# A change to a kernel

A Trainium2 kernel in Tile for eight cores. Each change is traced through the code before it is run; then its result is given, and at the end why.

## The inputs

From the reference program:

~~~python
kernel_name = 'mk_adj_resnorm_d4_adj_r2_2b5698'
~~~

The reference program's inputs, by name, type and shape, before any split over the cores:

~~~text
x: bfloat16 [2048, 64]
adj: bfloat16 [2048, 2048]
L0_gnn_theta: bfloat16 [2]
L0_gnn_W: bfloat16 [64, 64]
L0_gnn_b: bfloat16 [64]
L1_gnn_t: bfloat16 [1]
L2_gnn_W: bfloat16 [128, 64]
L2_gnn_b: bfloat16 [64]
L3_gnn_weight: bfloat16 [64, 64]
~~~

## The kernel

This version passes the check below.

~~~python
from concourse import mybir
import concourse.bass as bass
F32 = mybir.dt.float32
BF = mybir.dt.bfloat16
F16 = mybir.dt.float16
U32 = mybir.dt.uint32
AF = mybir.ActivationFunctionType
ALU = mybir.AluOpType
ET = mybir.EngineType
X = mybir.AxisListType.X
EPS = 1e-5
HALVES = ((0, 64), (64, 128))
def input_shard_spec():
    return {}
def group_slots(eng, pid):
    g = pid // 2
    h1, h0 = g // 2, g % 2
    return [eng.snap(e) for e in (g, h1 * 2 + (1 - h0), (1 - h1) * 2 + h0, (1 - h1) * 2 + (1 - h0))]
def kernel(tc, ins, outs):
    nc = tc.nc
    with tc.sbuf_pool(name="sb", bufs=1) as sb, tc.psum_pool(name="pm", bufs=1) as pm, tc.psum_pool(
        name="px", bufs=2
    ) as px, tc.manual_schedule(engines={ET.PE, ET.DVE, ET.Activation, ET.Pool, ET.SP}):
        _body(tc, nc, ins, outs, sb, pm, px)
def _body(tc, nc, ins, outs, sb, pm, px):
    adj, x, out = ins["adj"], ins["x"], outs[0]
    V, S, G, T = nc.vector, nc.scalar, nc.gpsimd, nc.tensor
    cdr = nc.dram_tensor("cdr", [2, 2048], F32)
    tbl = nc.dram_tensor("tbl", [2048, 256], F16)
    def tl(shape, dt, name):
        return sb.tile(shape, dt, name=name)
    pv = nc.vector.partition_id()
    vg = group_slots(nc.vector, pv)
    vr = [nc.vector.snap(e * 2) for e in vg]
    vown = [nc.vector.snap(pv % 2 * 2 + t) for t in range(2)]
    vsib = [nc.vector.snap(2 - pv % 2 * 2 + t) for t in range(2)]
    wr = tl([64, 3, 64], BF, "wr")
    w0 = tl([64, 64], BF, "w0")
    xo = tl([128, 2, 64], BF, "xo")
    th = tl([128, 2], BF, "th")
    S.dma_start(out=th[:], in_=ins["L0_gnn_theta"][:].unsqueeze(0).broadcast_to([128, 2]))
    S.dma_start(out=wr[:, 2, :], in_=ins["L3_gnn_weight"][:, :])
    ones = tl([128, 128], F32, "ones")
    G.memset(ones[:], 1.0)
    idf = tl([128, 128], F32, "idf")
    G.affine_select(out=idf[:], in_=ones[:], compare_op=ALU.is_equal, fill=0.0, base=0, pattern=[[-1, 128]], channel_multiplier=1)
    G.dma_start(out=wr[:, 0:2, :], in_=ins["L2_gnn_W"][:, :].rearrange("(h k) f -> k h f", k=64))
    G.dma_start(out=w0[:], in_=ins["L0_gnn_W"][:, :])
    gz = tl([128, 8], U32, "gz")
    for i in range(8):
        G.memset(gz[:, i : i + 1], 256 * i)
    e1 = tl([128, 1], F32, "e1")
    G.memset(e1[:], EPS)
    E = tl([128, 2, 128, 4], F16, "E")
    G.memset(E[:], 0.0)
    bb0 = tl([128, 64], BF, "bb0")
    bb2 = tl([128, 64], BF, "bb2")
    zb = tl([128, 512], BF, "zb")
    V.memset(zb[:], 0.0)
    idb = tl([128, 128], BF, "idb")
    V.tensor_copy(idb[:], idf[:])
    idh = tl([128, 128], F16, "idh")
    V.tensor_copy(idh[:], idf[:])
    xg = tl([128, 4], U32, "xg")
    for i in range(4):
        V.tensor_copy(xg[:, i : i + 1], gz[:, bass.ds(vr[i], 1)])
    cen = tl([64, 64], F16, "cen")
    V.tensor_scalar(cen[:], idf[0:64, 0:64], -1.0 / 64, None, op0=ALU.add)
    wcat = tl([64, 256], F16, "wcat")
    V.tensor_copy(wcat[:, 0:64], idf[0:64, 0:64])
    ps = nc.sync.partition_id()
    sg = group_slots(nc.sync, ps)
    sown = nc.sync.snap(ps % 2 * 2)
    ssib = nc.sync.snap(2 - ps % 2 * 2)
    adv = adj[:, :].rearrange("(a q) c -> a q c", q=4)
    Ao = [tl([128, 2, 512], BF, f"Ao{c}") for c in range(4)]
    As = [tl([128, 2, 512], BF, f"As{c}") for c in range(4)]
    Ag = [tl([128, 12, 512], BF, f"Ag{c}") for c in range(4)]
    def load(dst, g, q, n, c):
        nc.sync.dma_start(out=dst, in_=adv[bass.ds(sg[g] * 128, 128), q if n == 4 else bass.ds(q, n), bass.ds(sg[c] * 512, 512)])
    def load_rows(c, g, q, n):
        k = 4 * (g - 1) + q
        load(Ag[c][:, k : k + n, :], g, slice(0, 4) if n == 4 else q, n, c)
    def gate(dst):
        G.memset(dst, 0.0)
    for c in range(4):
        load(Ao[c][:], 0, sown, 2, c)
    nc.sync.dma_start(out=xo[:], in_=x[:, :].rearrange("(a q) f -> a q f", q=4)[bass.ds(sg[0] * 128, 128), bass.ds(sown, 2), :])
    load(As[0][:], 0, ssib, 2, 0)
    for q in range(3):
        load_rows(0, 1, q, 1)
    dall = tl([128, 8, 2], F32, "dall")
    vall = tl([128, 8, 2], F32, "vall")
    call = tl([128, 8, 2], F32, "call")
    Yall = [tl([128, 8, 64], F16, f"Yall{t}") for t in range(2)]
    Y3all = [tl([128, 8, 64], F16, f"Y3all{t}") for t in range(2)]
    oall = tl([128, 8, 2, 64], BF, "oall")
    shared = [dall[:], vall[:], call[:], tbl[:, :], Yall[0][:], Yall[1][:], Y3all[0][:], Y3all[1][:], oall[:]]
    with tc.collective(replica_groups=[list(range(8))], shared_outs=shared, sems=10) as cc:
        def bcast(i, dst, src, pat):
            cc.remote_dma_broadcast_einops(dst[:], src[:], remote_sem=cc.sems[i], repeat=pat)
            cc.wait_inc(cc.sems[i], 16, acquire=[dst[:]])
        tg = tl([128, 2], F32, "tg")
        S.activation(tg[:], th[:], AF.Sigmoid)
        t0i = tl([128, 1, 128], F32, "t0i")
        S.activation(t0i[:, 0, :], idf[:], AF.Copy, scale=tg[:, 0:1])
        warm = tl([128, 1], F32, "warm")
        S.activation(warm[:], e1[:], AF.Abs_reciprocal_sqrt)
        def fill(n, nm):
            pf = pm.tile([128, 512], F32, name=nm)
            for _ in range(n):
                T.matmul(pf[:], lhsT=zb[:, 0:128], rhs=zb[:], start=True, stop=True, skip_group_check=True)
        AT = [tl([128, 4, 256], BF, f"AT{g}") for g in range(4)]
        rs = tl([128, 2, 4], F32, "rs")
        junks = [tl([128, 512], BF, f"junk{i}") for i in range(4)]
        wc = tl([64, 256], F16, "wc")
        w0c = tl([64, 256], F16, "w0c")
        w3t = tl([64, 64], F16, "w3t")
        xT = tl([64, 2, 128], BF, "xT")
        tm = tl([128, 2, 256], F16, "tm")
        fill(4, "pm00")
        pz = pm.tile([64, 64], BF, name="pm10")
        T.transpose(pz[:], wr[:, 2, :], idb[0:64, 0:64])
        fill(1, "pm00")
        V.tensor_copy(wcat[:, 64:128], wr[:, 1, :])
        V.tensor_copy(wcat[:, 128:192], wr[:, 0, :])
        V.tensor_copy(w3t[:], pz[:])
        p1 = pm.tile([64, 64], F32, name="pm01")
        T.matmul(p1[:], lhsT=w3t[:], rhs=cen[:], start=True, stop=True)
        dmine = tl([128, 2], F32, "dmine")
        for g in range(4):
            pool, nm = (px, "px") if g < 2 else (pm, f"pm2{g % 2}")
            pt = pool.tile([128, 4, 2, 128], BF, name=nm)
            for q in range(4):
                for it in range(2):
                    T.transpose(pt[:, q, it, :], Ao[g][:, it, q::4], idb[:])
            for t in range(2):
                V.tensor_scalar(junks[2 * (g % 2) + t][:], Ao[g][:, t, :], 1.0, None, op0=ALU.mult, op1=ALU.add, accum_out=rs[:, t, g : g + 1])
            if g == 0:
                V.tensor_copy(wcat[:, 192:256], p1[:])
            if g == 3:
                V.tensor_reduce(dmine[:], rs[:], axis=X, op=ALU.add)
                bcast(0, dall, dmine, "R p f -> S p R f")
                gate(Ag[0][:, 3, 0:1])
                load_rows(0, 1, 3, 1)
                for gg in (2, 3):
                    for q2 in range(4):
                        load_rows(0, gg, q2, 1)
                load(As[1][:], 0, ssib, 2, 1)
                load_rows(1, 1, 0, 2)
            S.copy(AT[g][:], pt[:].rearrange("p a b c -> p a (b c)"))
            if g == 1:
                p1 = pm.tile([64, 256], F32, name="pm11")
                T.matmul(p1[:], lhsT=cen[:], rhs=wcat[:], start=True, stop=True)
                S.copy(wc[:], p1[:])
        Bo = tl([128, 2, 256], F16, "Bo")
        B = tl([128, 14, 256], F16, "B")
        rdo = tl([128, 2], F32, "rdo")
        V.reciprocal(rdo[:], dmine[:])
        rto = tl([128, 2], F32, "rto")
        for t in range(2):
            u = 1 - t
            V.tensor_scalar(Bo[:, t : t + 1, 128 * u : 128 * u + 128], AT[0][:, bass.ds(vown[t], 1), 128 * u : 128 * u + 128], rdo[:, t : t + 1], tg[:, 1:2], op0=ALU.mult, op1=ALU.mult)
        p3 = px.tile([64, 2, 128], BF, name="px")
        for t in range(2):
            T.transpose(p3[:, t, :], xo[:, t, :], idb[:])
        fill(3, "pm00")
        P = [[None, None] for _ in range(4)]
        for c in range(3):
            for t in range(2):
                P[c][t] = pm.tile([128, 512], F32, name=f"pm{c}{t}")
        def rows(c, kt, c0=0, c1=512):
            return As[c][:, kt, c0:c1] if kt < 2 else Ag[c][:, kt - 2, c0:c1]
        def own(c, ts=((0, 1), (1, 0), (0, 0), (1, 1))):
            for kt, t in ts:
                T.matmul(P[c][t][:], lhsT=Bo[:, kt, 128 * t : 128 * t + 128], rhs=Ao[c][:, kt, :], start=kt != t, stop=False, skip_group_check=True)
        def chunk(c, ts, k0, k1=14):
            for kt in range(k0, k1):
                for t in ts:
                    T.matmul(P[c][t][:], lhsT=B[:, kt, 128 * t : 128 * t + 128], rhs=rows(c, kt), start=False, stop=kt == 13, skip_group_check=True)
        for c in range(3):
            own(c, ((0, 1), (1, 0)))
        p2 = px.tile([64, 256], F32, name="px")
        T.matmul(p2[:], lhsT=w0[:], rhs=wc[:], start=True, stop=True)
        ri = tl([128, 16], F32, "ri")
        drel = tl([128, 16], F32, "drel")
        for i in range(4):
            V.tensor_copy(drel[:, 4 * i : 4 * i + 4], dall[:, bass.ds(vr[i], 2), :].rearrange("p s t -> p (s t)"))
        V.reciprocal(ri[:], drel[:])
        dinv = tl([128, 16], F32, "dinv")
        S.activation(dinv[:], drel[:], AF.Abs_reciprocal_sqrt)
        rdt = tl([128, 16], F32, "rdt")
        V.tensor_scalar(rdt[:], ri[:], tg[:, 1:2], None, op0=ALU.mult)
        def mkb_act(k0, k1):
            for kt in range(k0, k1):
                S.activation(B[:, kt, :], AT[(kt + 2) // 4][:, (kt + 2) % 4, :], AF.Copy, scale=rdt[:, kt + 2 : kt + 3])
        def mkb(k0, k1):
            for kt in range(k0, k1):
                V.tensor_scalar(B[:, kt, :], AT[(kt + 2) // 4][:, (kt + 2) % 4, :], rdt[:, kt + 2 : kt + 3], None, op0=ALU.mult)
        def rel(src, name):
            r = tl([128, 16], F32, name)
            for i in range(4):
                V.tensor_copy(r[:, 4 * i : 4 * i + 4], src[:, bass.ds(vr[i], 2), :].rearrange("p s t -> p (s t)"))
            return r
        def hilo(src, name):
            hl = tl([128, 2, 16], BF, name)
            V.tensor_copy(hl[:, 0, :], src)
            V.tensor_tensor(hl[:, 1, :], src, hl[:, 0, :], op=ALU.subtract)
            return hl
        def matvec(hl, name):
            p = px.tile([128, 2, 2], F32, name="px")
            for kt in range(16):
                for t in range(2):
                    T.matmul(p[:, t, :], lhsT=AT[kt // 4][:, kt % 4, 128 * t : 128 * t + 128], rhs=hl[:, :, kt], start=(kt == 0 and t == 0), stop=(kt == 15), skip_group_check=True)
            r = tl([128, 2], F32, name)
            V.tensor_reduce(r[:], p[:], axis=X, op=ALU.add)
            return r
        V.tensor_scalar(rto[:], rdo[:], tg[:, 1:2], None, op0=ALU.mult)
        dhl = hilo(dinv[:], "dhl")
        for t in range(2):
            V.scalar_tensor_tensor(Bo[:, t : t + 1, 128 * t : 128 * t + 128], AT[0][:, bass.ds(vown[t], 1), 128 * t : 128 * t + 128], rto[:, t : t + 1], t0i[:], op0=ALU.mult, op1=ALU.add)
        rsb = tl([128, 2], F32, "rsb")
        V.tensor_copy(rsb[:], rdt[:, bass.ds(vsib[0], 2)])
        for t in range(2):
            V.tensor_scalar(B[:, t : t + 1, :], AT[0][:, bass.ds(vsib[t], 1), :], rsb[:, t : t + 1], None, op0=ALU.mult)
        q1 = matvec(dhl, "q1")
        mkb(2, 4)
        vm = tl([128, 2], F32, "vm")
        V.tensor_tensor(vm[:], q1[:], rdo[:], op=ALU.mult)
        bcast(1, vall, vm, "R p f -> S p R f")
        gate(Ag[1][:, 2, 0:1])
        G.dma_start(out=bb0[:], in_=ins["L0_gnn_b"][:].unsqueeze(0).broadcast_to([128, 64]))
        G.dma_start(out=bb2[:], in_=ins["L2_gnn_b"][:].unsqueeze(0).broadcast_to([128, 64]))
        for gg, q in ((1, 2), (2, 0), (2, 2)):
            load_rows(1, gg, q, 2)
        for c in range(3):
            own(c, ((0, 0), (1, 1)))
        mkb_act(10, 14)
        S.copy(xT[:], p3[:])
        S.copy(w0c[:], p2[:])
        mkb(4, 10)
        dg = tl([128, 2, 128], F16, "dg")
        for t in range(2):
            V.tensor_copy(E[:, t, :, bass.ds(vown[t], 1)], idb[:].unsqueeze(2))
        for t in range(2):
            S.activation(dg[:, t, :], idf[:], AF.Copy, scale=dmine[:, t : t + 1])
        chunk(0, (0, 1), 0, 3)
        dio = tl([128, 2], F32, "dio")
        S.activation(dio[:], dmine[:], AF.Abs_reciprocal_sqrt)
        z1 = tl([128, 2], F32, "z1")
        V.tensor_scalar(z1[:], q1[:], tg[:, 0:1], None, op0=ALU.mult)
        vhl = hilo(rel(vall, "vrel")[:], "vhl")
        q2 = matvec(vhl, "q2")
        z2 = tl([128, 2], F32, "z2")
        V.scalar_tensor_tensor(z2[:], q2[:], tg[:, 1:2], z1[:], op0=ALU.mult, op1=ALU.add)
        z3 = tl([128, 2], F32, "z3")
        V.tensor_tensor(z3[:], z2[:], dio[:], op=ALU.mult)
        z4 = tl([128, 2], F32, "z4")
        V.scalar_tensor_tensor(z4[:], z3[:], 1.0, dmine[:], op0=ALU.add, op1=ALU.mult)
        ic = tl([128, 2], F32, "ic")
        cm = tl([128, 2], F32, "cm")
        S.activation(cm[:], z4[:], AF.Abs_reciprocal_sqrt)
        bcast(2, call, cm, "R p f -> S p R f")
        gate(Ag[1][:, 8, 0:1])
        for q in (0, 2):
            load_rows(1, 3, q, 2)
        nc.sync.dma_start(out=cdr[0, :].rearrange("(r p t) -> p r t", p=128, t=2), in_=call[:])
        nc.sync.dma_start(out=cdr[1, :].rearrange("(g p q) -> p g q", p=128, q=4), in_=call[:].rearrange("p (g s) t -> p g (s t)", s=2))
        cb = [tl([128, 512], F32, f"cb{c}") for c in range(4)]
        load(As[2][:], 0, ssib, 2, 2)
        for gg in range(1, 3):
            load_rows(2, gg, 0, 4)
        for c in range(4):
            h = c // 3
            nc.sync.dma_start(out=cb[c][:], in_=cdr[h : h + 1, bass.ds(sg[c] * 512, 512)].broadcast_to([128, 512]))
        load_rows(2, 3, 0, 4)
        load(As[3][:], 0, ssib, 2, 3)
        for gg in range(1, 4):
            load_rows(3, gg, 0, 4)
        V.reciprocal(ic[:], cm[:])
        chunk(0, (0, 1), 3)
        for t in range(2):
            T.matmul(P[0][t][:], lhsT=dg[:, t, :], rhs=E[:, t, :, :].rearrange("p a b -> p (a b)"), start=False, stop=True, skip_group_check=True)
        p4 = px.tile([128, 2, 256], F32, name="px")
        for t in range(2):
            T.matmul(p4[:, t, :], lhsT=xT[:, t, :], rhs=w0c[:], start=True, stop=True)
        S.copy(tm[:], p4[:])
        tall = tbl[:, :].rearrange("(r p t) f -> p r t f", p=128, t=2)
        inc = cc.remote_dma_broadcast_einops(tall, tm[:], remote_sem=cc.sems[3], repeat="R p t f -> S p R t f")
        cc.wait_inc(cc.sems[3], inc, acquire=[tall])
        th3 = tl([128, 4, 256], F16, "th3")
        nc.sync.dma_start(out=th3[:].rearrange("p (s t) f -> p s (t f)", s=2), in_=tbl[:, :].rearrange("(r p t) f -> p r (t f)", p=128, t=2)[:, bass.ds(sg[3] * 2, 2), :])
        ATa = tl([128, 8, 2, 256], BF, "ATa")
        for i in range(4):
            V.tensor_copy(ATa[:, bass.ds(vr[i], 2), :, :], AT[i][:].rearrange("p (s t) i -> p s t i", s=2))
        xb = tl([128, 2, 64], F32, "xb")
        V.tensor_tensor(xb[:], xo[:], bb0[:].unsqueeze(1).broadcast_to([128, 2, 64]), op=ALU.add)
        xi0 = tl([128, 2, 64], F16, "xi0")
        for t in range(2):
            V.tensor_scalar(xi0[:, t, :], xb[:, t, :], ic[:, t : t + 1], None, op0=ALU.mult)
        chunk(1, (0, 1), 0)
        p5 = px.tile([64, 2, 128], F16, name="px")
        for t in range(2):
            T.transpose(p5[:, t, :], xi0[:, t, :], idh[:])
        xiT = tl([64, 2, 128], F16, "xiT")
        S.copy(xiT[:], p5[:])
        eb = tl([128, 2], F32, "eb")
        V.tensor_scalar(eb[:], z4[:], EPS * EPS / 0.81, None, op0=ALU.mult)
        dgr = tl([128, 2], F32, "dgr")
        V.tensor_scalar(dgr[:], dmine[:], 1.0, 1.0, op0=ALU.add, op1=ALU.max)
        fl = tl([128, 2], F32, "fl")
        V.tensor_tensor(fl[:], dgr[:], dgr[:], op=ALU.mult)
        V.tensor_scalar(fl[:], fl[:], 1e-24, None, op0=ALU.mult)
        W = [tl([128, 2048], F32, f"W{t}") for t in range(2)]
        cv = [tl([128, 24], F32, f"cv{t}") for t in range(2)]
        ev = [tl([128, 24], F32, f"ev{t}") for t in range(2)]
        Gt = [tl([128, 4, 256], F16, f"G{t}") for t in range(2)]
        v8 = [tl([128, 8], F32, f"v8{t}") for t in range(2)]
        xi = [tl([128, 8], U32, f"xi{t}") for t in range(2)]
        xr = [tl([128, 8], U32, f"xr{t}") for t in range(2)]
        def scaled(c, t):
            V.tensor_tensor(
                W[t][:, 512 * c : 512 * c + 512].rearrange("p (s k t) -> p s k t", s=2, t=2),
                P[c][t][:].rearrange("p (k s t) -> p s k t", s=2, t=2),
                cb[c][:].rearrange("p (s k t) -> p s k t", s=2, t=2),
                op=ALU.mult,
            )
        def topk(c, t):
            V.max(cv[t][:, 8 * c : 8 * c + 8], W[t][:, 512 * c : 512 * c + 512])
        def early(t):
            V.max(v8[t][:], cv[t][:])
            V.max_index(xr[t][:], v8[t][:], W[t][:, 0:1536])
            V.tensor_tensor(xi[t][:, 0:4], xr[t][:, 0:4], xg[:, 0:1].broadcast_to([128, 4]), op=ALU.bitwise_xor)
            V.tensor_copy(ev[t][:, 0:4], v8[t][:, 0:4])
            for m in range(4):
                G.indirect_dma_start(out=Gt[t][:, m, :], out_offset=None, in_=tbl[:, :], in_offset=bass.IndirectOffsetOnAxis(ap=xi[t][:, m : m + 1], axis=0))
        for c in (0, 1):
            for t in range(2):
                scaled(c, t)
            for t in range(2):
                topk(c, t)
        for t in range(2):
            chunk(2, (t,), 0)
            scaled(2, t)
            topk(2, t)
            early(t)
        PIECES = (((0, 256), (256, 256)), ((0, 384), (384, 128)))
        Q = [[pm.tile([128, n], F32, name=f"pm{h}{t}") for h, (o, n) in enumerate(PIECES[t])] for t in range(2)]
        x2 = tl([128, 2, 64], F32, "x2")
        ztd = tl([128, 2, 64], F32, "ztd")
        x23 = tl([128, 2, 64], F32, "x23")
        Y = [tl([128, 64], F16, f"Y{t}") for t in range(2)]
        sx = tl([128, 2], F32, "sx")
        junkf = [tl([128, 64], F32, f"junkf{i}") for i in range(4)]
        rr = [tl([128, 1], F32, f"rr{t}") for t in range(2)]
        def half(t, h, k0=0, k1=16):
            o, n = PIECES[t][h]
            for kt in range(k0, min(k1, 2)):
                T.matmul(Q[t][h][:], lhsT=Bo[:, kt, 128 * t : 128 * t + 128], rhs=Ao[3][:, kt, o : o + n], start=kt == 0, stop=False, skip_group_check=True)
            for kt in range(max(k0 - 2, 0), k1 - 2):
                T.matmul(Q[t][h][:], lhsT=B[:, kt, 128 * t : 128 * t + 128], rhs=rows(3, kt, o, o + n), start=False, stop=(kt == 13), skip_group_check=True)
        def cand(t, h):
            o, n = PIECES[t][h]
            V.tensor_tensor(W[t][:, 1536 + o : 1536 + o + n], Q[t][h][:], cb[3][:, o : o + n], op=ALU.mult)
            V.max(ev[t][:, 4 + 8 * h : 12 + 8 * h], W[t][:, 1536 + o : 1536 + o + n])
        pu = [None, None]
        def l0pre(t):
            pu[t] = pm.tile([128, 256], F32, name=f"pm2{t}")
            T.matmul(pu[t][:], lhsT=xiT[:, t, :], rhs=wc[:], start=True, stop=False)
        def l0a(t, eng):
            f8 = sb.tile([128, 8], F32, name=f"f8{t}")
            V.max(f8[:], ev[t][:, 0:20])
            thr = f8[:, 3:4]
            we = sb.tile([128, 4], F32, name=f"we{t}")
            if eng is V:
                V.scalar_tensor_tensor(we[:], ev[t][:, 0:4], thr, ev[t][:, 0:4], op0=ALU.is_ge, op1=ALU.mult)
            else:
                G.tensor_scalar(we[:], ev[t][:, 0:4], thr, None, op0=ALU.is_ge)
                G.tensor_tensor(we[:], we[:], ev[t][:, 0:4], op=ALU.mult)
            M = sb.tile([128, 512], F16, name=f"M{t}")
            for h in range(2):
                w = W[t][:, 1536 + 256 * h : 1792 + 256 * h]
                V.scalar_tensor_tensor(M[:, 256 * h : 256 * h + 256], w, thr, w, op0=ALU.is_ge, op1=ALU.mult)
            dw = sb.tile([128, 4, 128], F16, name=f"dw{t}")
            for m in range(4):
                S.activation(dw[:, m, :], idh[:], AF.Copy, scale=we[:, m : m + 1])
            return M, dw
        def l0t(t, M, copy):
            pt = px.tile([128, 4, 128], F16, name="px")
            for k in range(4):
                T.transpose(pt[:, k, :], M[:, k::4], idh[:])
            MT = sb.tile([128, 4, 128], F16, name=f"MT{t}")
            copy(MT[:, 0:2, :], pt[:, 0:2, :])
            copy(MT[:, 2:4, :], pt[:, 2:4, :])
            return MT
        def l0pe(t, MT, dw):
            for m in range(4):
                T.matmul(pu[t][:], lhsT=dw[:, m, :], rhs=Gt[t][:, m, :], start=False, stop=False)
            for k in range(4):
                T.matmul(pu[t][:], lhsT=MT[:, k, :], rhs=th3[:, k, :], start=False, stop=(k == 3))
        def l0b(t):
            u = pu[t]
            ss = sb.tile([128, 1], F32, name=f"ss{t}")
            ja = sb.tile([128, 64], F32, name=f"ja{t}")
            S.activation(ja[:], u[:, 0:64], AF.Square, scale=((0.81 + EPS) / 64 / 0.81) ** 0.5, accum_out=ss[:])
            S.activation(rr[t][:], ss[:], AF.Abs_reciprocal_sqrt, bias=eb[:, t : t + 1])
            V.tensor_scalar(Y[t][:], u[:, 64:128], rr[t][:], None, op0=ALU.mult)
            bcast(4 + t, Yall[t], Y[t], "R p f -> S p R f")
        def l0z(t):
            u = pu[t]
            V.scalar_tensor_tensor(ztd[:, t, :], u[:, 128:192], rr[t][:], bb2[:], op0=ALU.mult, op1=ALU.add)
            V.scalar_tensor_tensor(ztd[:, t, :], ztd[:, t, :], dgr[:, t : t + 1], Y[t][:], op0=ALU.mult, op1=ALU.add)
            V.tensor_copy(zh[:, t, 0, :], ztd[:, t, :])
            V.tensor_tensor(zh[:, t, 1, :], ztd[:, t, :], zh[:, t, 0, :], op=ALU.subtract)
        def l0x(t):
            u = pu[t]
            S.activation(x2[:, t, :], u[:, 0:64], AF.Copy, scale=rr[t][:])
            S.activation(x23[:, t, :], u[:, 192:256], AF.Copy, scale=rr[t][:])
            S.activation(junkf[t][:], x2[:, t, :], AF.Square, scale=0.125, accum_out=sx[:, t : t + 1])
        zh = tl([128, 2, 2, 64], BF, "zh")
        for h in range(2):
            half(0, h)
            cand(0, h)
        M0, dw0 = l0a(0, V)
        half(1, 0, 0, 12)
        MT0 = l0t(0, M0, S.copy)
        half(1, 0, 12)
        l0pre(0)
        cand(1, 0)
        half(1, 1)
        l0pre(1)
        cand(1, 1)
        l0pe(0, MT0, dw0)
        M1, dw1 = l0a(1, G)
        fill(2, "pm00")
        MT1 = l0t(1, M1, V.tensor_copy)
        l0b(0)
        l0pe(1, MT1, dw1)
        l0z(0)
        l0b(1)
        l0z(1)
        l0x(0)
        l0x(1)
        pa = pm.tile([128, 2, 64], F32, name="pm10")
        def agg(p, t, k, rhs, first, last):
            T.matmul(p[:, t, :], lhsT=ATa[:, k // 2, k % 2, 128 * t : 128 * t + 128], rhs=rhs, start=first, stop=last, skip_group_check=True)
        for r in range(8):
            for t in range(2):
                agg(pa, t, 2 * r, Yall[0][:, r, :], r + t == 0, False)
        fill(3, "pm00")
        for t in range(2):
            for r in range(8):
                agg(pa, t, 2 * r + 1, Yall[1][:, r, :], False, False)
        for h in range(2):
            T.matmul(pa[:], lhsT=idb[:], rhs=zh[:, :, h, :], start=False, stop=h == 1, skip_group_check=True)
        q = tl([128, 2, 64], F16, "q")
        qa = tl([128, 2], F32, "qa")
        qb = tl([128, 2], F32, "qb")
        qc = tl([128, 2], F32, "qc")
        sxe = tl([128, 2], F32, "sxe")
        V.tensor_scalar(sxe[:], sx[:], EPS, None, op0=ALU.add)
        for t in range(2):
            V.tensor_scalar(q[:, t, :], pa[:, t, :], 0.0, 0.0, op0=ALU.max, op1=ALU.add, accum_out=qc[:, t : t + 1])
        k1 = tl([128, 2], F32, "k1")
        V.scalar_tensor_tensor(k1[:], qc[:], 1.0 / 4096, qc[:], op0=ALU.mult, op1=ALU.mult)
        for t in range(2):
            V.scalar_tensor_tensor(junkf[t][:], q[:, t, :], 1.0, q[:, t, :], op0=ALU.mult, op1=ALU.mult, accum_out=qa[:, t : t + 1])
        pq = px.tile([64, 2, 128], F16, name="px")
        for t in range(2):
            T.transpose(pq[:, t, :], q[:, t, :], idh[:])
        qT = tl([64, 2, 128], F16, "qT")
        S.copy(qT[:], pq[:])
        pw = px.tile([128, 2, 64], F32, name="px")
        for t in range(2):
            T.matmul(pw[:, t, :], lhsT=qT[:, t, :], rhs=wc[:, 192:256], start=(t == 0), stop=True, skip_group_check=True)
        rn = tl([128, 2], F32, "rn")
        am = tl([128, 2], F32, "am")
        V.tensor_tensor(am[:], qa[:], fl[:], op=ALU.max)
        S.activation(rn[:], am[:], AF.Abs_reciprocal_sqrt)
        k2 = tl([128, 2], F32, "k2")
        V.scalar_tensor_tensor(k2[:], qa[:], 1.0 / 64, k1[:], op0=ALU.mult, op1=ALU.subtract)
        for t in range(2):
            V.scalar_tensor_tensor(junkf[2 + t][:], q[:, t, :], 2.0 / 64, x2[:, t, :], op0=ALU.mult, op1=ALU.mult, accum_out=qb[:, t : t + 1])
        k3 = tl([128, 2], F32, "k3")
        r3 = tl([128, 2], F32, "r3")
        for t in range(2):
            V.scalar_tensor_tensor(k3[:, t : t + 1], k2[:, t : t + 1], rn[:, t : t + 1], qb[:, t : t + 1], op0=ALU.mult, op1=ALU.add)
        for t in range(2):
            S.activation(r3[:, t : t + 1], k3[:, t : t + 1], AF.Abs_reciprocal_sqrt, scale=rn[:, t : t + 1], bias=sxe[:, t : t + 1])
        y3f = tl([128, 2, 64], F32, "y3f")
        for t in range(2):
            V.scalar_tensor_tensor(y3f[:, t, :], pw[:, t, :], rn[:, t : t + 1], x23[:, t, :], op0=ALU.mult, op1=ALU.add)
        Y3 = [tl([128, 64], F16, f"Y3{t}") for t in range(2)]
        for t in range(2):
            V.tensor_scalar(Y3[t][:], y3f[:, t, :], r3[:, t : t + 1], None, op0=ALU.mult)
            bcast(6 + t, Y3all[t], Y3[t], "R p f -> S p R f")
        u3 = tl([128, 2, 64], F32, "u3")
        for t in range(2):
            V.scalar_tensor_tensor(u3[:, t, :], q[:, t, :], rn[:, t : t + 1], x2[:, t, :], op0=ALU.mult, op1=ALU.add)
        mu = tl([128, 2], F32, "mu")
        V.scalar_tensor_tensor(mu[:], qc[:], 1.0 / 64, rn[:], op0=ALU.mult, op1=ALU.mult)
        x3 = tl([128, 2, 64], F16, "x3")
        for t in range(2):
            V.tensor_scalar(x3[:, t, :], u3[:, t, :], mu[:, t : t + 1], r3[:, t : t + 1], op0=ALU.subtract, op1=ALU.mult)
        fill(8, "pm00")
        pb = pm.tile([128, 2, 64], F32, name="pm11")
        T.matmul(pb[:], lhsT=idh[:], rhs=x3[:], start=True, stop=False, skip_group_check=True)
        for u in range(2):
            for t in range(2):
                for r in range(8):
                    agg(pb, t, 2 * r + u, Y3all[u][:, r, :], False, u == 1 and r == 7)
        gs = tl([128, 2], F32, "gs")
        S.activation(junkf[0][:], pb[:, 0, :], AF.Square, scale=0.125, accum_out=gs[:, 0:1])
        S.activation(junkf[1][:], pb[:, 1, :], AF.Square, scale=0.125, accum_out=gs[:, 1:2])
        gr = tl([128, 2], F32, "gr")
        S.activation(gr[:], gs[:], AF.Abs_reciprocal_sqrt, bias=e1[:])
        o = tl([128, 2, 64], BF, "o")
        V.tensor_scalar(o[:, 0, :], pb[:, 0, :], gr[:, 0:1], None, op0=ALU.mult)
        V.tensor_scalar(o[:, 1, :], pb[:, 1, :], gr[:, 1:2], None, op0=ALU.mult)
        for h, (a, b) in enumerate(HALVES):
            bcast(8 + h, oall[a:b], o[a:b], "R p t f -> S p R t f")
    for h, (a, b) in enumerate(HALVES):
        (nc.sync, nc.scalar)[h].dma_start(
            out=out[:, :].rearrange("(g p q) f -> p g (q f)", p=128, q=4)[a:b],
            in_=oall[a:b].rearrange("p (g s) t f -> p g (s t f)", s=2),
        )
~~~

## The check

Each version is built for the chip and then run in the instruction-level simulator with its race detector on. The run must end, and the outputs must be finite and agree with the reference within bounds. A version can fail by a data race, a semaphore race, a deadlock, NaN or inf, wrong values, a read of memory that it has not written, or a refusal by the build. The simulator fills memory that was never written with NaN and refuses most reads of bytes that still belong to an earlier tile. Tile gives a tile its slot at its first write; tiles of one tag take their slots in the order in which the code first writes them, while other ready work may be reordered; a deadlock over slots is found when the kernel is built.

## Change 1, to the kernel above

~~~diff
--- before.py
+++ after.py
@@ -180,8 +180,6 @@
                     T.matmul(P[c][t][:], lhsT=B[:, kt, 128 * t : 128 * t + 128], rhs=rows(c, kt), start=False, stop=kt == 13, skip_group_check=True)
         for c in range(3):
             own(c, ((0, 1), (1, 0)))
-        p2 = px.tile([64, 256], F32, name="px")
-        T.matmul(p2[:], lhsT=w0[:], rhs=wc[:], start=True, stop=True)
         ri = tl([128, 16], F32, "ri")
         drel = tl([128, 16], F32, "drel")
         for i in range(4):
@@ -228,16 +226,25 @@
         vm = tl([128, 2], F32, "vm")
         V.tensor_tensor(vm[:], q1[:], rdo[:], op=ALU.mult)
         bcast(1, vall, vm, "R p f -> S p R f")
+        p2 = px.tile([64, 256], F32, name="px")
+        T.matmul(p2[:], lhsT=w0[:], rhs=wc[:], start=True, stop=True)
+        S.copy(xT[:], p3[:])
+        S.copy(w0c[:], p2[:])
+        for c in range(3):
+            own(c, ((0, 0), (1, 1)))
+        p4 = px.tile([128, 2, 256], F32, name="px")
+        for t in range(2):
+            T.matmul(p4[:, t, :], lhsT=xT[:, t, :], rhs=w0c[:], start=True, stop=True)
+        S.copy(tm[:], p4[:])
+        tall = tbl[:, :].rearrange("(r p t) f -> p r t f", p=128, t=2)
+        inc = cc.remote_dma_broadcast_einops(tall, tm[:], remote_sem=cc.sems[3], repeat="R p t f -> S p R t f")
+        cc.wait_inc(cc.sems[3], inc, acquire=[tall])
         gate(Ag[1][:, 2, 0:1])
         G.dma_start(out=bb0[:], in_=ins["L0_gnn_b"][:].unsqueeze(0).broadcast_to([128, 64]))
         G.dma_start(out=bb2[:], in_=ins["L2_gnn_b"][:].unsqueeze(0).broadcast_to([128, 64]))
         for gg, q in ((1, 2), (2, 0), (2, 2)):
             load_rows(1, gg, q, 2)
-        for c in range(3):
-            own(c, ((0, 0), (1, 1)))
         mkb_act(10, 14)
-        S.copy(xT[:], p3[:])
-        S.copy(w0c[:], p2[:])
         mkb(4, 10)
         dg = tl([128, 2, 128], F16, "dg")
         for t in range(2):
@@ -268,12 +275,14 @@
         nc.sync.dma_start(out=cdr[1, :].rearrange("(g p q) -> p g q", p=128, q=4), in_=call[:].rearrange("p (g s) t -> p g (s t)", s=2))
         cb = [tl([128, 512], F32, f"cb{c}") for c in range(4)]
         load(As[2][:], 0, ssib, 2, 2)
-        for gg in range(1, 3):
-            load_rows(2, gg, 0, 4)
+        load_rows(2, 1, 0, 4)
+        crow = tl([1, 4, 512], F32, "crow")
         for c in range(4):
             h = c // 3
-            nc.sync.dma_start(out=cb[c][:], in_=cdr[h : h + 1, bass.ds(sg[c] * 512, 512)].broadcast_to([128, 512]))
-        load_rows(2, 3, 0, 4)
+            nc.sync.dma_start(out=crow[:, c, :], in_=cdr[h : h + 1, bass.ds(sg[c] * 512, 512)])
+            G.partition_broadcast(cb[c][:], crow[:, c, :])
+        for gg in range(2, 4):
+            load_rows(2, gg, 0, 4)
         load(As[3][:], 0, ssib, 2, 3)
         for gg in range(1, 4):
             load_rows(3, gg, 0, 4)
@@ -281,13 +290,6 @@
         chunk(0, (0, 1), 3)
         for t in range(2):
             T.matmul(P[0][t][:], lhsT=dg[:, t, :], rhs=E[:, t, :, :].rearrange("p a b -> p (a b)"), start=False, stop=True, skip_group_check=True)
-        p4 = px.tile([128, 2, 256], F32, name="px")
-        for t in range(2):
-            T.matmul(p4[:, t, :], lhsT=xT[:, t, :], rhs=w0c[:], start=True, stop=True)
-        S.copy(tm[:], p4[:])
-        tall = tbl[:, :].rearrange("(r p t) f -> p r t f", p=128, t=2)
-        inc = cc.remote_dma_broadcast_einops(tall, tm[:], remote_sem=cc.sems[3], repeat="R p t f -> S p R t f")
-        cc.wait_inc(cc.sems[3], inc, acquire=[tall])
         th3 = tl([128, 4, 256], F16, "th3")
         nc.sync.dma_start(out=th3[:].rearrange("p (s t) f -> p s (t f)", s=2), in_=tbl[:, :].rearrange("(r p t) f -> p r (t f)", p=128, t=2)[:, bass.ds(sg[3] * 2, 2), :])
         ATa = tl([128, 8, 2, 256], BF, "ATa")
@@ -422,9 +424,9 @@
             half(0, h)
             cand(0, h)
         M0, dw0 = l0a(0, V)
-        half(1, 0, 0, 12)
+        half(1, 0, 0, 14)
         MT0 = l0t(0, M0, S.copy)
-        half(1, 0, 12)
+        half(1, 0, 14)
         l0pre(0)
         cand(1, 0)
         half(1, 1)
@@ -441,6 +443,7 @@
         l0z(1)
         l0x(0)
         l0x(1)
+        fill(3, "pm00")
         pa = pm.tile([128, 2, 64], F32, name="pm10")
         def agg(p, t, k, rhs, first, last):
             T.matmul(p[:, t, :], lhsT=ATa[:, k // 2, k % 2, 128 * t : 128 * t + 128], rhs=rhs, start=first, stop=last, skip_group_check=True)
~~~

### Trace

1. The hunks in order.
- Hunk 1 removes the `p2` tile (tag `px`, 2 slots) and its matmul from before the first matvec.
- Hunk 2 puts after `bcast(1, ...)`: `p2`, the copies to `xT` and `w0c`, the diagonal `own`, `p4`, the copy to `tm`, and the table broadcast on `cc.sems[3]`. The Ag[1] gate, the bias loads and `mkb_act(10, 14)` now follow.
- Hunk 3 adds `crow` [1,4,512] F32. It replaces four broadcast DMAs into `cb[c]` by row DMAs plus `G.partition_broadcast`, and moves `load_rows(2, 2, ...)` after them.
- Hunk 4 removes the old `p4`/table block.
- Hunk 5 changes the split of `half(1, 0, ...)` from 12 to 14.
- Hunk 6 adds `fill(3, "pm00")` before `pa`.

2. Slots of tag `px`. The new first-write order is pt0, pt1, p3, matvec q1, p2, p4, matvec q2, p5. With two slots, p3 replaces pt0 after `S.copy(AT[0])`, and q1's tile replaces pt1 after `S.copy(AT[1])`. Next, p2 needs p3 or q1's tile to be released. Could that be a cycle? p3 is released by `S.copy(xT[:], p3[:])`, which reads only the p3 transposes and follows the `dinv` activation on ScalarE. `dinv` needs `drel`, which needs `dall`; neither needs p2. q1's tile is released by `V.tensor_reduce`, which waits only for the matvec. Either release is reachable.

3. p4 next. It takes the other slot or p2's, and both readers, `S.copy(xT)` and `S.copy(w0c)`, stand before it in the text. `S.copy(w0c)` needs p2's matmul, which precedes it on PE. q2's tile then needs p2's or p4's release, the latter by `S.copy(tm)`. ScalarE order is dinv, xT, w0c, tm, mkb_act. No copy in that list waits for a PE instruction that stands behind a B row from `mkb_act`: `chunk(0, (0, 1), 0, 3)` comes after p4 on PE. The chain is acyclic.

4. Are the moved operands written? `w0` comes from a G DMA. `wc` is written by `S.copy(wc[:], p1[:])` at g == 1. `xT`, `w0c` and `tm` are allocated early, and their only writers are now the moved lines. The diagonal `own` reads `Bo[:, t, 128t:...]`, written by the `scalar_tensor_tensor` loop before `q1`. Its accumulation keeps `start=kt != t`, so (0,0) and (1,1) add to what (1,0) and (0,1) began in the banks pm00 to pm21. p2 and p4 sit in the px banks, so their start flags do not clear the bits of P. The two p4 matmuls write disjoint columns, and neither is accumulated onto.

5. The table broadcast. `tbl` is read only by `th3` and the indirect gathers, both after `cc.wait_inc(cc.sems[3], inc, acquire=[tall])`. Does sems[3] before sems[2] confuse waits? Each broadcast has its own index: 0, 1, 3, 2, 4 to 9, within `sems=10`. `tm` has one writer, so a late send cannot read altered bytes. Could eight cores wait in a ring? Each sends `tm` from local work plus `dall`; the order is the same on all cores, and nothing before the send needs `call` or the gate. No cycle across cores appears.

6. What the removed position ordered. The table formerly came after `call`. The consumers of `call` are the cdr DMAs on SP, which still follow `bcast(2, ...)`. The gate memset on `Ag[1][:, 2, 0:1]` only delays SP, and `load_rows(1, 1, 2, 2)` writes k = 2, 3, overlapping it as before. The gate on k = 8 likewise precedes `load_rows(1, 3, 0, 2)`. The memset bytes are overwritten by loads before any matmul reads them. SP's later loads wait longer, but nothing ahead of the gate needs them: PE up to p4 uses Ao, Bo and AT only.

7. The cb path. For c = 0, h = 0: cdr[0:1, 512·sg[0]...] fills crow[0, 0, :], 2 KiB. For c = 2, h = 0 still; for c = 3, h = 1. This is the same mapping as the removed DMA. The destination [1,512] matches the source [1,512]. Each G instruction reads crow[:, c, :], which that iteration's DMA wrote, and the next DMA writes a disjoint slice. Tile carries the cdr-to-crow and crow-to-cb dependences. The readers of cb, `scaled` and `cand`, come after.

8. Is `G.partition_broadcast` legal? Both operands are in SBUF, so the rule that GpSimd cannot touch PSUM is respected, and cross-partition movement is what the Trainium skill's GPSIMD page assigns to that engine. The skill does not say whether this particular builder call has further arguments or needs a loaded library; the deciding lines are not printed. The source is one partition at 0 and the destination spans 128, as the name suggests.

9. Pool and SP. Pool waits in turn for four crow DMAs. On SP these follow the cdr stores, `load(As[2])` and `load_rows(2, 1, 0, 4)`, which depend on `call` and on earlier gates only. Pool's following work, `early`'s gathers, comes later, and no SP instruction before crow needs it. This closes with no cycle. The Ag[2] rows 4 to 11 load later, but `chunk(2, ...)` comes after them in text.

10. Space. crow costs 8192 bytes per partition. Large items: Ao, As and Ag 65,536; AT 8,192; junk 4,096; B and Bo 8,192; cb 8,192; W 16,384; ATa 8,192; Gt 4,096; M, dw and MT 6,144; shared Y and o tiles 6,144. The rest is near 20 KB. About 160 KB with crow, against roughly 208 KiB usable.

11. The half split. `half(1, 0, 0, 14)` runs Bo kt 0, 1, then B kt 0 to 11. `half(1, 0, 14)` runs range(14, 2), which is empty, then range(12, 14), so kt = 12, 13 with stop at 13. All 16 terms appear once. l0t's transposes between them go to a px bank.

12. The added fill. pm00 was last held by `fill(2, "pm00")`, after Q[0][0] had been read by `cand(0, 0)`. Three start/stop matmuls of zb write a bank nobody reads. `pa` is in pm10, whose earlier Q[0][1] was read by `cand(0, 1)`. PE order suffices.

13. Weighing: no fault follows from the printed lines. The riskiest new access is the Pool broadcast into `cb`, closed for data by `in_=cdr[h : h + 1, ...]` into `crow[:, c, :]` just ahead of it, with the builder's acceptance of the call left open. The slot reorder closes at `S.copy(xT[:], p3[:])`. The forecast is a pass, with a build refusal as the main remaining risk.

Verdict before the run: it passes the check (chance of passing: 80 in 100).

### Result

The version passed the check.

## Why change 1 passed

A near version deadlocked:

~~~text
concourse.bass_interp.DeadlockException: Deadlock detected!
Tile px_381 (needed by I-382, InstMatmult from kernel.py::235) is waiting for a slot of tag 'px' (without tag= or offset=, a tile's tag is its name) of pool 'px' (bufs=2); all of that tag's slots are held by px_292, px_373.
If the tiles on a line above must be live at the same time, raise bufs= for their tag or give some of them another tag.
Core 0, ins I-383, InstMatmult from kernel.py::235 deadlocked waiting for instruction I-382, InstMatmult from kernel.py::235 to start in instruction I-383
[cut]
~~~

From that version to this one:

~~~diff
--- before.py
+++ after.py
@@ -229,4 +229,6 @@
         p2 = px.tile([64, 256], F32, name="px")
         T.matmul(p2[:], lhsT=w0[:], rhs=wc[:], start=True, stop=True)
+        S.copy(xT[:], p3[:])
+        S.copy(w0c[:], p2[:])
         for c in range(3):
             own(c, ((0, 0), (1, 1)))
@@ -234,6 +236,4 @@
         for t in range(2):
             T.matmul(p4[:, t, :], lhsT=xT[:, t, :], rhs=w0c[:], start=True, stop=True)
-        S.copy(xT[:], p3[:])
-        S.copy(w0c[:], p2[:])
         S.copy(tm[:], p4[:])
         tall = tbl[:, :].rearrange("(r p t) f -> p r t f", p=128, t=2)
~~~

The riskiest place is tag `px`, which has `bufs=2`. The tiles first-written up to the end of the moved block are, after pt0 and pt1, p3, the q1 matvec tile, p2 and p4 in that order; the block itself writes the last two. q1's tile is freed by its `V.tensor_reduce`, so p4's first matmul needs p3 or p2 to be released.

In this version `S.copy(xT[:], p3[:])` and `S.copy(w0c[:], p2[:])` stand before `p4 = px.tile(...)`. The xT copy needs only the p3 transposes, and the w0c copy needs only p2's earlier matmul. So both slots come free without p4, and `xT` and `w0c` are written before p4's matmuls read them.

The near version has both copies after p4's matmuls. Its message says px_381, needed by I-382, waits while px_292 and px_373 hold all slots. By the diff's second hunk header, line 235 of the near version is p4's matmul, so px_381 is p4. The message gives the holders only as ids; by the code they are p3 and p2, the only earlier px tiles whose readers stand after p4. p4 waits for copies that stand after it and overwrite the very operands its matmuls name, so they cannot go first. I-383, from the same line 235, is p4's second matmul and waits behind I-382.

The earlier passing kernel had the copies ahead of p4 too. The deciding rule comes from the message: a tile waits while all slots of its tag are held. The near deadlock yields no program for a chip.

The trace in hindsight. Step 3 decided it: both readers "stand before it in the text". Step 2's account of the slots holds.

Step 6 is false in "PE up to p4 uses Ao, Bo and AT only": PE also reads `zb`, `xo`, `idb`, `w0`, `wc`, `dhl`, `xT` and `w0c`, among others. None of these is loaded behind the moved gate, so its conclusion stands.

Step 12's "PE order suffices" is false for `pa`: DVE reads Q[0][1] in `cand(0, 1)`, so pm10 needs that reader's release, which Tile adds.

The other recounts agree: the 16 terms of the half, semaphores 0 to 9, and crow's 8192 bytes. Step 10's "near 20 KB" was an estimate. Step 8 left `partition_broadcast` open; build and simulator accepted it, on a chip it is not run.

To carry over. When a block that uses a two-slot PSUM tag is moved, list the tiles holding the slots at each new first write and check that the last reader of at least one of them does not depend on it, directly or through other work.
